# Exp weights, scan terms and sign sums re-homed among the PSUM banks of the edge loop

A Trainium2 kernel in raw Bass, reviewed for correctness before it was run.

## The reference

~~~python
import numpy as np
import jax
import jax.numpy as jnp
def _softmax(x, axis=-1):
    return jax.nn.softmax(x, axis=axis)
def _gelu(x):
    return jax.nn.gelu(x, approximate=True)
def _silu(x):
    return jax.nn.silu(x)
def _sigmoid(x):
    return jax.nn.sigmoid(x)
def _layernorm(x, axis=-1, eps=1e-05):
    m = jnp.mean(x, axis=axis, keepdims=True)
    v = jnp.var(x, axis=axis, keepdims=True)
    return (x - m) / jnp.sqrt(v + eps)
def _scatter_add(tgt, idx, src, axis=0):
    return tgt.at[idx].add(src)
def _segment_sum(src, seg, n):
    return jax.ops.segment_sum(src, seg, n)
kernel_name = 'mk_gnn_preln_d1_gnn_r8_5e6148'
def setup_inputs(seed: int=0):
    np.random.seed(seed)
    _w = jnp.asarray
    def _rec_inputs():
        import jax
        import jax.numpy as jnp
        _gk = jax.random.key(seed)
        x = -0.0005121 + 1.001 * jax.random.normal(jax.random.fold_in(_gk, 1), (12500, 32), jnp.float32)
        src = jax.random.randint(jax.random.fold_in(_gk, 2), (400000,), 0, 12500, jnp.int32)
        dst = jax.random.randint(jax.random.fold_in(_gk, 3), (400000,), 0, 12500, jnp.int32)
        _o = jnp.argsort(dst, stable=True)
        src = src[_o]
        dst = dst[_o]
        edge_attr_16 = 0.00012405 + 0.99998 * jax.random.normal(jax.random.fold_in(_gk, 11), (400000, 16), jnp.float32)
        edge_type_8 = jax.random.randint(jax.random.fold_in(_gk, 13), (400000,), 0, 8, jnp.int32)
        node_type_4 = jax.random.randint(jax.random.fold_in(_gk, 14), (12500,), 0, 4, jnp.int32)
        return (x, src, dst, edge_attr_16, edge_type_8, node_type_4)
    x, src, dst, edge_attr_16, edge_type_8, node_type_4 = _rec_inputs()
    def _L0_gnn_setup():
        import jax, jax.numpy as jnp
        import numpy as np
        N = 12500
        E = 200000
        IN = 32
        OUT = 32
        NT = 4
        ET = 8
        ETE = 16
        ED = 16
        EAE = 16
        SLOPE = 0.2
        def _lrelu(v):
            return jnp.where(v >= 0, v, SLOPE * v)
        key = jax.random.key(seed)
        ks = jax.random.split(key, 10)
        x = jax.random.normal(ks[0], (N, IN), jnp.float32)
        edge_index = jax.random.randint(ks[1], (2, E), 0, N)
        node_type = jax.random.randint(ks[2], (N,), 0, NT)
        edge_type = jax.random.randint(ks[3], (E,), 0, ET)
        edge_attr = jax.random.normal(ks[4], (E, ED), jnp.float32)
        s = 1.0 / np.sqrt(IN)
        hetero_w = jax.random.uniform(ks[5], (NT, IN, OUT), jnp.float32, -s, s)
        hetero_b = jnp.zeros((NT, OUT), jnp.float32)
        edge_type_emb = jax.random.normal(ks[6], (ET, ETE), jnp.float32)
        edge_attr_w = jax.random.normal(ks[7], (ED, EAE), jnp.float32) / np.sqrt(ED)
        att_w = jax.random.normal(ks[8], (2 * OUT + ETE + EAE, 1), jnp.float32) * 0.1
        lin_w = jax.random.normal(ks[9], (OUT + EAE, OUT), jnp.float32) / np.sqrt(OUT + EAE)
        return dict(x=x, edge_attr=edge_attr, hetero_w=hetero_w, hetero_b=hetero_b, edge_type_emb=edge_type_emb, edge_attr_w=edge_attr_w, att_w=att_w, lin_w=lin_w, edge_index=edge_index, node_type=node_type, edge_type=edge_type)
    _L0_gnn_all = _L0_gnn_setup()
    _L0_gnn_in = {k: v for k, v in _L0_gnn_all.items() if k in ('hetero_w', 'hetero_b', 'edge_type_emb', 'edge_attr_w', 'att_w', 'lin_w')}
    del _L0_gnn_all
    return {'x': x, 'src': src, 'dst': dst, 'edge_attr_16': edge_attr_16, 'edge_type_8': edge_type_8, 'node_type_4': node_type_4, 'L0_gnn_hetero_w': _L0_gnn_in['hetero_w'], 'L0_gnn_hetero_b': _L0_gnn_in['hetero_b'], 'L0_gnn_edge_type_emb': _L0_gnn_in['edge_type_emb'], 'L0_gnn_edge_attr_w': _L0_gnn_in['edge_attr_w'], 'L0_gnn_att_w': _L0_gnn_in['att_w'], 'L0_gnn_lin_w': _L0_gnn_in['lin_w']}
def reference(x, src, dst, edge_attr_16, edge_type_8, node_type_4, L0_gnn_hetero_w, L0_gnn_hetero_b, L0_gnn_edge_type_emb, L0_gnn_edge_attr_w, L0_gnn_att_w, L0_gnn_lin_w):
    import jax
    import jax.numpy as jnp
    def _L0_gnn_ref(x, edge_attr, hetero_w, hetero_b, edge_type_emb, edge_attr_w, att_w, lin_w, edge_index, node_type, edge_type):
        import jax, jax.numpy as jnp
        import numpy as np
        N = 12500
        E = 200000
        IN = 32
        OUT = 32
        NT = 4
        ET = 8
        ETE = 16
        ED = 16
        EAE = 16
        SLOPE = 0.2
        def _lrelu(v):
            return jnp.where(v >= 0, v, SLOPE * v)
        xl = jnp.einsum('ni,nio->no', x, hetero_w[node_type]) + hetero_b[node_type]
        src, dst = (edge_index[0], edge_index[1])
        ete = _lrelu(edge_type_emb[edge_type])
        eae = _lrelu(edge_attr @ edge_attr_w)
        x_i = xl[dst]
        x_j = xl[src]
        alpha = _lrelu(jnp.concatenate([x_i, x_j, ete, eae], axis=-1) @ att_w)
        amax = jax.ops.segment_max(alpha, dst, num_segments=N)
        alpha = jnp.exp(alpha - amax[dst])
        denom = jax.ops.segment_sum(alpha, dst, num_segments=N)
        alpha = alpha / (denom[dst] + 1e-16)
        msg = jnp.concatenate([x_j, eae], axis=-1) @ lin_w * alpha
        out = jax.ops.segment_sum(msg, dst, num_segments=N)
        return out
    edge_index = jnp.stack([src, dst])
    h = jnp.maximum(_layernorm(x, axis=-1), 0.0)
    x = x + _L0_gnn_ref(h, edge_attr_16, L0_gnn_hetero_w, L0_gnn_hetero_b, L0_gnn_edge_type_emb, L0_gnn_edge_attr_w, L0_gnn_att_w, L0_gnn_lin_w, edge_index, node_type_4, edge_type_8)
    return x
_drawn_inputs = setup_inputs
def setup_inputs(seed=0):
    import zlib
    import numpy as np
    out = dict(_drawn_inputs(seed))
    spreads = {'L0_gnn_hetero_b': (0.0, 0.1)}
    factors = {'L0_gnn_edge_type_emb': 4.747}
    for name, (base, spread) in spreads.items():
        noise = np.random.default_rng([zlib.crc32(name.encode()), seed]).standard_normal(out[name].shape)
        drawn = base * np.exp(spread * noise) if base else spread * noise
        out[name] = jnp.asarray(drawn.astype(out[name].dtype))
    for name, factor in factors.items():
        out[name] = (out[name] * factor).astype(out[name].dtype)
    return out
~~~

## The kernel before

This version passed the check below.

Parts that the change does not touch are left out, as marked.

~~~python
import concourse.bass as bass
from concourse import mybir
from contextlib import ExitStack
N_NODES = 12500
N_EDGES = 400000
F_IN = 32
F_EDGE = 16
N_NODE_TYPES = 4
N_EDGE_TYPES = 8
SLOPE = 0.2
P = 128
EPP = N_EDGES // P
NPP = -(-N_NODES // P)
N_PAD = P * NPP
T = 25
CHUNKS = EPP // T
U = 5
ITERS = CHUNKS // U
BLOCK = 5
BPC = T // BLOCK
N_BLOCKS = N_EDGES // BLOCK
NO_ROWS = 10
DIGITS = (98, 4, 4, 8, 8)
DIGIT_AT = (0, 98, 102, 106, 114)
KD = sum(DIGITS)
LO = 128
PICK_T = 4
PICKS = -(-T // PICK_T)
TS = (4, 3, 4, 3, 4)
TS_BEFORE = (0, 4, 7, 11, 14)
TS_ITER = sum(TS)
TSM = max(TS)
SEL = CHUNKS * TSM
G = 5
TG = T // G
YW = F_IN + 2
NG = 7
GN = NPP // NG
VW = F_IN + 1
RW = F_IN + 3
META = 2 * T + 1
BIG = 3.0e38
OUT_OF = -float(2 ** 126)
ROUND = 12582912.0
N7 = 7
NODE_ITERS = NPP // N7
WARM_UP = 14
MB = N7 * N_NODE_TYPES
def gnn_kernel(nc, x, meta, dst_rows, dst_tmajor, type_tmajor, sel_src, row_edges, row_last, edge_attr_t, node_type,
               hetero_wT, hetero_bT, edge_type_emb, edge_attr_w, att_w, lin_w, out):
    fp32, bf16, i32 = mybir.dt.float32, mybir.dt.bfloat16, mybir.dt.int32
    ALU, ACT, AX = mybir.AluOpType, mybir.ActivationFunctionType, mybir.AxisListType
    ds = bass.ds
    table_dram = nc.dram_tensor("table_dram", (N_PAD, YW), fp32, kind="Internal").ap()
    digit_dram = nc.dram_tensor("digit_dram", (len(DIGITS), CHUNKS, T * P), bf16, kind="Internal").ap()
    score_dram = nc.dram_tensor("score_dram", (N_PAD,), fp32, kind="Internal").ap()
    sel_code_dram = nc.dram_tensor("sel_code_dram", (CHUNKS, TSM * P), mybir.dt.float16, kind="Internal").ap()
    rows_dram = nc.dram_tensor("rows_dram", (N_EDGES + N_PAD * BLOCK, RW), fp32, kind="Internal").ap()
# ... lines 59 to 63 left out
    with ctx:
        def sb(name, shape, dt=fp32):
            return ctx.enter_context(nc.sbuf_tensor(name, shape, dt))
        def sem(name):
            return ctx.enter_context(nc.semaphore(name))
# ... lines 69 to 93 left out
            "p (n f) -> p n f", f=F_IN)
        h = sb("h", [P, NPP, F_IN])
        node_buf = sb("node_buf", [P, NPP * RW])
        table = node_buf[:, 0:NPP * YW].rearrange("p (n f) -> p n f", f=YW)
        def in_node_buf(at, shape, parts=P):
            size = shape[0] * shape[1]
            return node_buf[0:parts, at:at + size].rearrange("p (a b) -> p a b", b=shape[1])
        stat = sb("stat", [P, 4, NPP])
        ntype = sb("ntype", [P, NPP], i32)
        ntype_f = sb("ntype_f", [P, NPP])
        tmask = sb("tmask", [P, NPP, N_NODE_TYPES])
        hm = [sb(f"hm{k}", [P, N7, P]) for k in range(2)]
        hmask = [sb(f"hmask{k}", [P, MB]) for k in range(2)]
        hmT = [sb(f"hmT{k}", [P, N7 * P]) for k in range(2)]
        maskT = [sb(f"maskT{k}", [MB, P]) for k in range(2)]
        s_node = sb("s_node", [P, NPP])
        s_full = sb("s_full", [P, LO])
        s_rest = sb("s_rest", [P, LO])
        s_dst = sb("s_dst", [P, 3, LO], bf16)
        lo_digit = [sb(f"lo_digit{k}", [P, LO]) for k in range(3)]
        out_of = sb("out_of", [P, LO])
        row_base = sb("row_base", [P, 6])
        row_code = sb("row_code", [P, 1])
        digit_pen = sb("digit_pen", [P, 3])
        type_col = sb("type_col", [P, 1])
        type_row = sb("type_row", [P, N_EDGE_TYPES])
        dst_f = sb("dst_f", [P, EPP])
        hi_f = sb("hi_f", [P, EPP])
        dst_i = hi_f[:].bitcast(i32)
        meta_sb = [sb(f"meta{u}", [P, META], i32) for u in range(U)]
        attr_sb = [sb(f"attr{u}", [G * F_EDGE, TG * P]) for u in range(U)]
        hib_sb = [sb(f"hib{u}", [P, T * P], bf16) for u in range(U)]
        gath = [sb(f"gath{u}", [P, T, YW]) for u in range(U)]
        rows = [sb(f"rows{u}", [P, T, RW]) for u in range(U)]
        onehot = sb("onehot", [P, T * P], bf16)
        digit_i = node_buf[:, 0:EPP].bitcast(i32)
        digit_b = [onehot[:, 0:EPP], *(b[:, 0:EPP] for b in hib_sb[1:])]
        type_i = h[:].rearrange("p n f -> p (n f)")[:, 0:EPP].bitcast(i32)
        eae_s = in_node_buf(0, [2, TG * P // 2], G * F_EDGE)
        eae = in_node_buf(TG * P, [2, TG * P // 2], G * F_EDGE)
        dstc = [sb(f"dstc{u}", [P, T + 1]) for u in range(U)]
        hic = [sb(f"hic{u}", [P, BPC]) for u in range(U)]
        loc = [sb(f"loc{u}", [P, BPC]) for u in range(U)]
        sign_hi = hi_f[:, 0:BPC * P // 2].bitcast(bf16).rearrange("p (t m) -> p t m", m=P)
        sign_lo = hi_f[:, BPC * P // 2:BPC * (P + NPP) // 2].bitcast(bf16).rearrange("p (t m) -> p t m", m=NPP)
        pen = sb("pen", [P, T])
        dscore = sb("dscore", [P, T])
        msg = in_node_buf(2 * TG * P, [T, VW])
        alpha = sb("alpha", [P, T])
        mrun = sb("mrun", [P, T + 1])
        args = sb("args", [P, 2, T])
        wts = sb("wts", [P, 2, T])
        terms = in_node_buf(2 * TG * P + T * VW, [VW, T + 1])
        keep = sb("keep", [P, VW, T + 1])
        sums = sb("sums", [P, VW, T + 1])
        sel_code = sb("sel_code", [P, SEL], mybir.dt.float16)
        sel_node = sb("sel_node", [P, SEL])
        code_sb = [dst_f[:, (NG + u) * (TSM * P // 2):(NG + u + 1) * (TSM * P // 2)].bitcast(mybir.dt.float16)
                   for u in range(U)]
        sel_onehot = dst_f[:, 0:NG * TSM * P // 2].bitcast(bf16).rearrange("p (g e) -> p g e", g=NG)
        sel_mask = sb("sel_mask", [P, TSM, GN])
        sel_prod = h[:].rearrange("p n f -> p (n f)")[:, T * NPP:T * NPP + VW * GN].rearrange("p (f n) -> p f n", n=GN)
        table_group = [table[:, g * GN:(g + 1) * GN, 0:VW].rearrange("p n f -> p f n") for g in range(NG)]
        part_rest = [b[:].rearrange("p a b -> p (a b)")[:, 0:VW * GN].rearrange("p (f n) -> p f n", n=GN)
                     for b in (*rows, *hm)]
        def part_of(k, g):
            return parts[:, k, g, :].rearrange("p (f n) -> p f n", n=GN)
        last_in_buf = [(buf.rearrange("p (n j f) -> p n j f", j=BLOCK, f=RW), n) for buf, n in (
            *((b[:].bitcast(fp32)[:, 0:9 * BLOCK * RW], 9) for b in hib_sb),
            (dst_f[:, 0:17 * BLOCK * RW], 17), (hi_f[:, 0:17 * BLOCK * RW], 17),
            (node_buf[:, 0:19 * BLOCK * RW], 19))][::-1]
        last_at = [sum(n for _, n in last_in_buf[0:k]) for k in range(len(last_in_buf) + 1)]
        is_node = hm[0][:].rearrange("p a b -> p (a b)")[:, 0:NPP * (BLOCK + 1)].rearrange("p (n j) -> p n j", j=BLOCK + 1)
        is_last = hm[1][:].rearrange("p a b -> p (a b)")[:, 0:NPP * BLOCK].rearrange("p (n j) -> p n j", j=BLOCK)
        no_rows = gath[0][:].rearrange("p a b -> p (a b)")[:, 0:NO_ROWS * RW].rearrange("p (n f) -> p n f", f=RW)
        sel_tmp = [h[:].rearrange("p n f -> p (n f)")[:, k * 2 * SEL:(k + 1) * 2 * SEL] for k in range(3)]
        differ = sb("differ", [P, P], bf16)
        sign_sums = sb("sign_sums", [P, NPP])
        sign_parts = sb("sign_parts", [P, 3, NPP], bf16)
        cnt = sb("cnt", [P, NPP])
        pos = sb("pos", [P, NPP], i32)
        redge_i = sb("redge_i", [P, 4], i32)
        redge = sb("redge", [P, 4])
        rlast_i = sb("rlast_i", [P, P], i32)
        rlast = sb("rlast", [P, P])
        head = sb("head", [P, 8])
        head_idx = sb("head_idx", [P, 2], i32)
        own = sb("own", [P, RW])
        tails = sb("tails", [P, RW])
        contrib = sb("contrib", [P, P])
        mtail = sb("mtail", [P, P])
        wtail = sb("wtail", [P, P])
        wtailT = sb("wtailT", [P, P])
        fix = sb("fix", [P, 4])
        joined = sb("joined", [P, RW])
        scale = sb("scale", [P, 2, NPP])
        falls = sb("falls", [P, 2])
        unsorted = sb("unsorted", [P, 1])
        unsorted_i = sb("unsorted_i", [P, 1], i32)
        before_me = sb("before_me", [P, P])
        tile_rows = sb("tile_rows", [P, RW])
        next_row = sb("next_row", [P, 2])
        mg = sb("mg", [P, 8])
        merge_idx = sb("merge_idx", [P, 2], i32)
        def bank(name, n=1):
            return ctx.enter_context(nc.psum_tensor(name, [P, n, 512], fp32))
        ps_attr = bank("ps_attr", 2)
        ps_msg = bank("ps_msg", 2)
        ps_pick = bank("ps_pick", 2)
        ps_misc = bank("ps_misc", 2)
        ps_sel = ps_misc
        ps_signs = ps_msg[:, 1, 2 * G * VW:2 * G * VW + NPP]
        ps_hmT = [ps_attr, ps_pick]
        weights_in = sem("weights_in")
        zeroed = sem("zeroed")
        diag_in = sem("diag_in")
        x_in = sem("x_in")
        dst_in = sem("dst_in")
        consts = sem("consts")
        dve_step = sem("dve_step")
        signs_ready = sem("signs_ready")
        signs_mm = sem("signs_mm")
        signs_summed = sem("signs_summed")
        places_ready = sem("places_ready")
        sign_parts_ready = sem("sign_parts_ready")
        differ_mm = sem("differ_mm")
        node_w_mm = sem("node_w_mm")
        node_w_sb = sem("node_w_sb")
        node_b7_ready = sem("node_b7_ready")
        maskT_sb = sem("maskT_sb")
        head_counted = sem("head_counted")
        var_ready = sem("var_ready")
        dev_ready = sem("dev_ready")
        zeros_ready = sem("zeros_ready")
        hm_ready = sem("hm_ready")
        hmT_mm = sem("hmT_mm")
        hmT_sb = sem("hmT_sb")
        tab_mm = sem("tab_mm")
        tab_sb = sem("tab_sb")
        table_out = sem("table_out")
        digit_ready = sem("digit_ready")
        digits_out = sem("digits_out")
        type_in = sem("type_in")
        s_node_ready = sem("s_node_ready")
        s_node_out = sem("s_node_out")
        s_full_in = sem("s_full_in")
        s_parts = sem("s_parts")
        sel_in = sem("sel_in")
        codes_ready = sem("codes_ready")
        codes_out = sem("codes_out")
        code_in = [sem(f"code_in{u}") for u in range(U)]
        sel_first_ready = sem("sel_first_ready")
        sel_onehot_ready = sem("sel_onehot_ready")
        part_copied = sem("part_copied")
        rest_ready = sem("rest_ready")
        parts_ready = sem("parts_ready")
        sel_mm = sem("sel_mm")
        sel_read = sem("sel_read")
        gather_turns = sem("gather_turns")
        meta_in = [sem(f"meta_in{u}") for u in range(U)]
        attr_in = [sem(f"attr_in{u}") for u in range(U)]
        hib_in = [sem(f"hib_in{u}") for u in range(U)]
        gathered = [sem(f"gathered{u}") for u in range(U)]
# ... lines 257 to 260 left out
        msg_mm = sem("msg_mm")
        msg_added = sem("msg_added")
        onehot_ready = sem("onehot_ready")
        pick_mm = sem("pick_mm")
        picked = sem("picked")
        args_ready = sem("args_ready")
        exp_done = sem("exp_done")
        keep_ready = sem("keep_ready")
        sums_ready = sem("sums_ready")
        rows_sums = sem("rows_sums")
        head_idx_ready = sem("head_idx_ready")
# ... lines 272 to 305 left out
        out_done = sem("out_done")
        def count(n):
            return n + 1
        def selected(i, u):
# ... lines 310 to 318 left out
        def _(sp):
# ... lines 320 to 374 left out
            with sp.Fori(1, ITERS) as i:
                for u in range(U):
                    sp.wait_ge(sums_ready, count(i * U + u + 1 - U))
                    sp.dma_start(meta_sb[u][:], meta[:, ds(i * U + u, 1), :].rearrange("p a m -> p (a m)")).then_inc(
                        meta_in[u], 16)
# ... lines 380 to 384 left out
            flag = is_unsorted(sp)
            sp.wait_ge(sel_mm, count(ITERS * TS_ITER))
            sp.dma_start(x_sb, x).then_inc(x_in, 16)
            with sp.If(flag < 1):
# ... lines 389 to 462 left out
                        buf[:, n, :, :].rearrange("p j f -> p (j f)"), None, row_blocks,
                        bass.IndirectOffsetOnAxis(ap=pos[:, last_at[k] + n:last_at[k] + n + 1], axis=0)).then_inc(
                        last_in[k], 16)
        @block.scalar
        def _(act):
            start_at_one(act, hmT_sb, rows_sums, *stored)
            act.wait_ge(node_rows_ready, 1)
            act.dma_start(node_rows.rearrange("p (a n) f -> p a (n f)", n=NO_ROWS),
                          no_rows.rearrange("p n f -> p (n f)").unsqueeze(1).broadcast_to(
                              [P, NPP * BLOCK // NO_ROWS, NO_ROWS * RW])).then_inc(node_rows_out, 16)
            act.wait_ge(node_w_mm, 1)
            nc.scalar.copy(node_w[:], ps_misc[:, 0, 0:YW])
            nc.scalar.copy(node_b[:], ps_misc[0:MB, 0, YW:2 * YW]).then_inc(node_w_sb, 1)
            act.wait_ge(var_ready, 1)
            nc.scalar.sqrt(stat[:, 3, :], stat[:, 2, :]).then_inc(dev_ready, 1)
            with act.Fori(0, NODE_ITERS // 2) as i:
                for k in range(2):
                    n = i * 2 + k
                    act.wait_ge(hmT_mm, n + 1)
                    act.wait_ge(tab_mm, n + 1)
                    for b, w in enumerate((4 * P, 3 * P)):
                        last = nc.scalar.copy(hmT[k][:, b * 4 * P:b * 4 * P + w], ps_hmT[k][:, b, 0:w])
                    last.then_inc(hmT_sb, 1)
            act.wait_ge(tab_sb, NODE_ITERS + 2)
            for g in range(NG):
                nc.scalar.copy(part_of(0, g), table_group[g]).then_inc(part_copied, 1)
            for g in range(NG):
                act.wait_ge(rest_ready, g + 1)
                nc.scalar.copy(part_of(1, g), part_rest[g]).then_inc(part_copied, 1)
            for g in range(NG):
                act.wait_ge(rest_ready, NG + g + 1)
                last = nc.scalar.copy(part_of(2, g), part_rest[g])
            last.then_inc(parts_ready, 1)
            act.wait_ge(parts_ready, 1)
            act.wait_ge(head_counted, 1)
            act.wait_ge(table_out, 16)
            def scale_attr(c):
                act.wait_ge(attr_mm, c + 1)
                act.wait_ge(eae_ready, count(c))
                nc.scalar.mul(eae_s, ps_attr[0:G * F_EDGE, :, 0:TG * P // 2], SLOPE).then_inc(eae_scaled, 1)
            def chunk(i, u, final):
                c = i * U + u
                act.wait_ge(places_ready, c + 1)
                act.wait_ge(signs_mm, count(c))
                for t in range(BPC):
                    nc.scalar.activation(sign_hi[:, t, :], half128[:], ACT.Sign, bias=hic[u][:, t:t + 1],
                                         scale=-1.0)
                    last = nc.scalar.activation(sign_lo[:, t, :], half128[:, 0:NPP], ACT.Sign,
                                                bias=loc[u][:, t:t + 1], scale=-1.0)
                last.then_inc(signs_ready, 1)
                act.wait_ge(args_ready, c + 1)
                nc.scalar.activation(wts[:], args[:], ACT.Exp).then_inc(exp_done, 1)
                act.wait_ge(stored[u], i * 16 + 1)
                nc.scalar.copy(rows[u][:, :, VW], mrun[:, 1:T + 1])
                nc.scalar.copy(rows[u][:, :, VW + 1], dstc[u][:, 1:T + 1])
                act.wait_ge(exp_done, c + 1)
                act.wait_ge(sums_ready, count(c))
                nc.scalar.copy(keep[:, :, 1:T + 1], wts[:, 1:2, :].broadcast_to([P, VW, T])).then_inc(
                    keep_ready, 1)
                if not final:
                    scale_attr(c + 1)
                act.wait_ge(sums_ready, count(c + 1))
                nc.scalar.copy(rows[u][:, :, 0:VW], sums[:, :, 1:T + 1].rearrange("p f t -> p t f")).then_inc(
                    rows_sums, 1)
                act.wait_ge(rows_sums, count(c + 1))
                act.dma_start(rows_pm[:, ds(c * T, T), :], rows[u][:]).then_inc(stored[u], 16)
            scale_attr(0)
            with act.Fori(0, ITERS - 1) as i:
                for u in range(U):
                    chunk(i, u, False)
            for u in range(U):
                chunk(ITERS - 1, u, u == U - 1)
            flag = is_unsorted(act)
            with act.If(flag < 1):
                act.wait_ge(targs_ready, 1)
                nc.scalar.activation(wtail[:], mtail[:], ACT.Exp)
                nc.scalar.activation(fix[:, 2:3], fix[:, 1:2], ACT.Exp).then_inc(texp_done, 1)
            with act.If(flag >= 1):
                with act.Fori(0, EPP) as t:
                    act.wait_ge(merge_args, t + 1)
                    nc.scalar.activation(wtail[:], mtail[:], ACT.Exp)
                    nc.scalar.activation(fix[:, 2:3], fix[:, 1:2], ACT.Exp).then_inc(merge_exp, 1)
        @block.tensor
        def _(pe):
            pe.sem_inc(tab_mm, 2)
            start_at_one(pe, pick_mm, msg_mm, sel_mm, signs_mm)
            pe.wait_ge(weights_in, 9 * 16)
            nc.tensor.matmul(ps_misc[:, 0, 0:YW], het_wT[:], scores_w[:], start=True, stop=True)
            pe.wait_ge(node_b7_ready, 1)
            nc.tensor.matmul(ps_misc[0:MB, 0, YW:2 * YW], het_bT7[:].rearrange("f a b -> f (a b)"), scores_w[:],
                             start=True, stop=True).then_inc(node_w_mm, 1)
            pe.wait_ge(consts, 2)
            pe.wait_ge(node_w_sb, 1)
            pe.wait_ge(node_b7_ready, 2)
            def transposes(n, k):
                pe.wait_ge(hm_ready, n + 1)
                if not isinstance(n, int) or n:
                    pe.wait_ge(hmT_sb, n)
                    pe.wait_ge(maskT_sb, n)
                nc.tensor.transpose(ps_msg[0:MB, k, 0:P], hmask[k][:], ident[:])
                for j in range(N7):
                    last = nc.tensor.transpose(ps_hmT[k][:, j // 4, j % 4 * P:(j % 4 + 1) * P], hm[k][:, j, :],
                                               ident[:])
                last.then_inc(hmT_mm, 1)
            def products(n, k):
                pe.wait_ge(hmT_sb, count(n + 1))
                pe.wait_ge(maskT_sb, count(n + 1))
                pe.wait_ge(tab_sb, n + 1)
                nc.tensor.matmul(ps_misc[:, k, 0:N7 * YW], maskT[k][:], node_b7[:].rearrange("p a b -> p (a b)"),
# ... lines 572 to 582 left out
            with pe.Fori(0, NODE_ITERS // 2 - 1) as i:
                transposes(i * 2 + 1, 1)
                products(i * 2, 0)
                transposes(i * 2 + 2, 0)
                products(i * 2 + 1, 1)
            transposes(NODE_ITERS - 1, 1)
            products(NODE_ITERS - 2, 0)
            products(NODE_ITERS - 1, 1)
            pe.wait_ge(falls_ready, 1)
            nc.tensor.matmul(ps_misc[:, 0, 0:1], before_me[:], falls[:, 0:1], start=True, stop=True).then_inc(
                falls_mm, 1)
            pe.wait_ge(s_parts, 1)
            pe.wait_ge(diag_in, 3 * G * 16)
            def select(i, u, j):
                pe.wait_ge(sel_onehot_ready if j else sel_first_ready, i * U + u + 1)
                pe.wait_ge(sel_read, count(selected(i, u) + (j - 1 if j > 1 else 0)))
                for g in range(NG):
                    for k in range(3):
                        last = nc.tensor.matmul(ps_sel[:, j % 2, 0:VW * GN], sel_onehot[:, g, j * P:(j + 1) * P],
                                                parts[:, k, g, :], start=(g == 0 and k == 0),
                                                stop=(g == NG - 1 and k == 2))
                last.then_inc(sel_mm, 1)
            def dst_scores(c, g):
                pe.wait_ge(onehot_ready, c + 1)
                pe.wait_ge(picked, count(c * PICKS + (g - 1 if g else 0)))
                for t in range(g * PICK_T, min(T, (g + 1) * PICK_T)):
                    j = t - g * PICK_T
                    for k in range(3):
                        last = nc.tensor.matmul(ps_pick[:, g % 2, j * LO:(j + 1) * LO],
                                                onehot[0:KD, t * P:(t + 1) * P], s_dst[0:KD, k, :],
                                                start=(k == 0), stop=(k == 2))
                last.then_inc(pick_mm, 1)
            def attr_product(i, u):
                pe.wait_ge(attr_in[u], (i + 1) * 16)
                for b in range(2):
                    last = nc.tensor.matmul(ps_attr[0:G * F_EDGE, b, 0:TG * P // 2], attr_w[:],
                                            attr_sb[u][:, b * (TG * P // 2):(b + 1) * (TG * P // 2)],
                                            start=True, stop=True)
                last.then_inc(attr_mm, 1)
            def chunk(i, u, final):
                c = i * U + u
                after = (i if u < U - 1 else i + 1, (u + 1) % U)
                dst_scores(c, 0)
                dst_scores(c, 1)
                if not final:
                    select(*after, 0)
                dst_scores(c, 2)
                dst_scores(c, 3)
                pe.wait_ge(eae_ready, count(c + 1))
                if not final:
                    attr_product(*after)
                pe.wait_ge(msg_added, count(c))
                pe.wait_ge(signs_summed, count(c + 1))
                eae_flat = eae.rearrange("k a b -> k (a b)")
                for g in range(TG):
                    last = nc.tensor.matmul(ps_msg[:, g // 3, g % 3 * G * VW:(g % 3 + 1) * G * VW],
                                            eae_flat[:, g * P:(g + 1) * P], msg_w[:], start=True, stop=True)
                last.then_inc(msg_mm, 1)
                for g in range(4, PICKS):
                    dst_scores(c, g)
                if not final:
                    select(*after, 1)
                    select(*after, 2)
                pe.wait_ge(signs_ready, c + 1)
                pe.wait_ge(msg_added, count(c + 1))
                for t in range(BPC):
                    last = nc.tensor.matmul(ps_signs, sign_hi[:, t, :], sign_lo[:, t, :], start=(t == 0),
                                            stop=(t == BPC - 1))
                last.then_inc(signs_mm, 1)
                if not final:
                    for j in range(3, TS[after[1]]):
                        select(*after, j)
            attr_product(0, 0)
            pe.wait_ge(parts_ready, 1)
            for j in range(TS[0]):
                select(0, 0, j)
            with pe.Fori(0, ITERS - 1) as i:
                for u in range(U):
                    chunk(i, u, False)
            for u in range(U):
                chunk(ITERS - 1, u, u == U - 1)
            pe.wait_ge(sign_parts_ready, 1)
            for k in range(3):
                last = nc.tensor.matmul(ps_misc[:, 1, 0:NPP], differ[:], sign_parts[:, k, :], start=(k == 0),
                                        stop=(k == 2))
            last.then_inc(differ_mm, 1)
            flag = is_unsorted(pe)
            with pe.If(flag < 1):
                pe.wait_ge(tails_in, 16)
                pe.wait_ge(head_idx_ready, 1)
                nc.tensor.transpose(ps_misc[:, 0, 0:P], mtail[:], ident[:]).then_inc(mtail_mm, 1)
                pe.wait_ge(texp_done, 1)
                nc.tensor.transpose(ps_misc[:, 0, P:2 * P], wtail[:], ident[:]).then_inc(wtailT_mm, 1)
                pe.wait_ge(wtailT_sb, 1)
                nc.tensor.matmul(ps_misc[:, 0, 2 * P:2 * P + VW], wtailT[:], tails[:, 0:VW], start=True,
                                 stop=True).then_inc(tsum_mm, 1)
            with pe.If(flag >= 1):
                with pe.Fori(0, EPP) as t:
                    pe.wait_ge(merge_keys, t + 1)
                    nc.tensor.transpose(ps_misc[:, 0, 0:P], mtail[:], ident[:])
                    nc.tensor.transpose(ps_misc[:, 0, P:2 * P], contrib[:], ident[:]).then_inc(merge_keys_mm, 1)
                    pe.wait_ge(merge_exp, t + 1)
                    nc.tensor.transpose(ps_misc[:, 1, 0:P], wtail[:], ident[:]).then_inc(merge_wT_mm, 1)
# ... lines 686 to 689 left out
        def _(dve):
            v = nc.vector
            dve.sem_inc(tab_sb, 2)
            start_at_one(dve, maskT_sb, eae_ready, signs_summed, picked, msg_added, sums_ready, sel_read)
            steps = [0]
            def done(ins, at=0):
# ... lines 696 to 733 left out
            v.memset(no_rows[:, :, VW + 1:RW], -1.0).then_inc(node_rows_ready, 1)
            v.memset(ps_signs, 0.0)
            done(v.memset(mrun[:], 0.0))
            dve.wait_ge(weights_in, 9 * 16)
# ... lines 738 to 769 left out
            def from_psum(n, k):
                dve.wait_ge(hmT_mm, n + 1)
                dve.wait_ge(tab_mm, n + 1)
                v.tensor_copy(maskT[k][:], ps_msg[0:MB, k, 0:P]).then_inc(maskT_sb, 1)
            def table_rows(n, k):
                dve.wait_ge(tab_mm, n + 3)
# ... lines 776 to 892 left out
            def select_first(i, u):
                c = i * U + u
                dve.wait_ge(code_in[u], (i + 1) * 16)
                if not isinstance(c, int) or c:
                    dve.wait_ge(sel_mm, count(selected(i, u) - TS[u - 1] + 1))
                select_onehots(u, slice(0, P), sel_first_ready)
            def select_others(i, u):
                c = i * U + u
                dve.wait_ge(sel_mm, count(selected(i, u)))
                select_onehots(u, slice(P, TS[u] * P), sel_onehot_ready)
                return step(v.tensor_tensor(sel_mask[:], sel_node[:, ds(c * TSM, TSM)].unsqueeze(2).broadcast_to(
                    [P, TSM, GN]), free98[:, 0:GN].unsqueeze(1).broadcast_to([P, TSM, GN]), ALU.is_equal))
            def take_product(i, u, j):
                dve.wait_ge(sel_mm, count(selected(i, u) + j + 1))
                v.tensor_tensor(sel_prod, ps_sel[:, j % 2, 0:VW * GN].rearrange("p (f n) -> p f n", n=GN),
                                sel_mask[:, j:j + 1, :].broadcast_to([P, VW, GN]), ALU.mult).then_inc(sel_read, 1)
            def take_sum(i, u, j):
                dve.wait_ge(sel_read, count(selected(i, u) + j + 1))
                return step(v.tensor_reduce(gath[u][:, T - 1 - j, 0:VW], sel_prod, AX.X, ALU.add))
            def picks(c, g):
                dve.wait_ge(pick_mm, count(c * PICKS + g + 1))
                tiles = slice(g * PICK_T, min(T, (g + 1) * PICK_T))
                n = tiles.stop - tiles.start
                v.tensor_reduce(dscore[:, tiles], ps_pick[:, g % 2, 0:n * LO].rearrange("p (t m) -> p t m", m=LO),
                                AX.X, ALU.max).then_inc(picked, 1)
            def sum_signs(c):
                dve.wait_ge(signs_mm, count(c))
                dve.wait_ge(signs_summed, count(c))
                v.tensor_tensor(sign_sums[:], sign_sums[:], ps_signs, ALU.add).then_inc(signs_summed, 1)
            def dst_onehot(i, u):
                dve.wait_ge(hib_in[u], (i + 1) * 16 * len(DIGITS))
                v.tensor_scalar(onehot[0:KD, :], hib_sb[u][0:KD, :], row_code[0:KD, :], None, ALU.is_equal).then_inc(
                    onehot_ready, 1)
            def chunk(i, u, at, final):
# ... lines 927 to 934 left out
                dve.wait_ge(eae_scaled, c + 1)
                dve.wait_ge(msg_mm, count(c))
                v.tensor_tensor(eae, eae_s, ps_attr[0:G * F_EDGE, :, 0:TG * P // 2], ALU.max).then_inc(
                    eae_ready, 1)
                if not final:
# ... lines 940 to 951 left out
                dve.wait_ge(gathered[u], (i + 1) * (16 * (T - TS[u])))
                dve.wait_ge(msg_mm, count(c + 1))
                v.tensor_tensor(msg[:, 0:3 * G, :], gath[u][:, 0:3 * G, 0:VW],
                                ps_msg[:, 0, 0:3 * G * VW].rearrange("p (t f) -> p t f", f=VW), ALU.add)
                v.tensor_tensor(msg[:, 3 * G:T, :], gath[u][:, 3 * G:T, 0:VW],
                                ps_msg[:, 1, 0:2 * G * VW].rearrange("p (t f) -> p t f", f=VW),
                                ALU.add).then_inc(msg_added, 1)
                step(v.tensor_copy(mrun[:, 0:1], mrun[:, T:T + 1]))
                dve.wait_ge(msg_added, count(c + 1))
                dve.wait_ge(picked, count((c + 1) * PICKS))
                k = step(v.tensor_tensor(alpha[:], msg[:, :, F_IN], dscore[:], ALU.add))
                if not final:
# ... lines 964 to 972 left out
                need(k, at)
                k = step(v.tensor_tensor(args[:, 1, :], mrun[:, 0:T], pen[:], ALU.add))
                v.tensor_tensor(args[:, 0, :], alpha[:], mrun[:, 1:T + 1], ALU.subtract)
                need(k, at)
                v.tensor_tensor(args[:, 1, :], args[:, 1, :], mrun[:, 1:T + 1], ALU.subtract).then_inc(
                    args_ready, 1)
                if not final:
                    place(1, *after, at)
                dve.wait_ge(sums_ready, count(c))
                v.tensor_copy(terms[:, :, 0:1], sums[:, :, T:T + 1])
                if not final:
                    place(2, *after, at)
                if not final:
                    take_product(*after, 2)
                if not final:
                    place(3, *after, at)
                dve.wait_ge(exp_done, c + 1)
                v.tensor_copy(terms[:, F_IN, 1:T + 1], wts[:, 0, :])
                k = step(v.tensor_tensor(terms[:, 0:F_IN, 1:T + 1].rearrange("p f t -> p t f"), msg[:, :, 0:F_IN],
                                         wts[:, 0, :].unsqueeze(2).broadcast_to([P, T, F_IN]), ALU.mult))
                if not final:
                    k_take = take_sum(*after, 2)
                dve.wait_ge(keep_ready, c + 1)
                dve.wait_ge(rows_sums, count(c))
                need(k, at)
                v.tensor_tensor_scan(sums[:].rearrange("p f t -> p (f t)"), keep[:].rearrange("p f t -> p (f t)"),
                                     terms.rearrange("p f t -> p (f t)"), 0.0, ALU.mult,
                                     ALU.add).then_inc(sums_ready, 1)
                if not final:
                    for j in range(3, TS[after[1]]):
# ... lines 1003 to 1014 left out
            STEPS = U * 12 + TS_ITER
# ... lines 1016 to 1022 left out
            sum_signs(CHUNKS)
            dve.wait_ge(signs_summed, count(CHUNKS + 1))
            done(v.tensor_copy(sign_parts[:, 0, :], sign_sums[:]))
            done(v.tensor_tensor(cnt[:], sign_sums[:], sign_parts[:, 0, :], ALU.subtract))
# ... lines 1027 to 1060 left out
            with dve.If(flag >= 1):
# ... lines 1062 to 1064 left out
                STEPS = 14
# ... lines 1066 to 1125 left out
def kernel(x, src, dst, edge_attr_16, edge_type_8, node_type_4, L0_gnn_hetero_w, L0_gnn_hetero_b,
# ... lines 1127 to 1139 left out
    row_edges = np.stack([rows[:, 0], rows[:, -1], np.concatenate([none, rows[:-1, -1]]),
                          np.concatenate([rows[1:, 0], none])], axis=1)
    attr = np.asarray(edge_attr_16).reshape(P, CHUNKS, TG, G, F_EDGE).transpose(3, 4, 1, 2, 0)
    sel = src.reshape(P, CHUNKS, T)[:, :, :T - 1 - TSM:-1]
    arrays = {
# ... lines 1145 to 1151 left out
        "row_last_in": rows[:, -1],
        "edge_attr_t_in": attr.reshape(G * F_EDGE, CHUNKS, TG * P),
        "node_type_in": np.concatenate([node_type, np.zeros((pad,), node_type.dtype)]).reshape(P, NPP),
        "hetero_wT_in": np.asarray(L0_gnn_hetero_w).transpose(2, 0, 1).reshape(F_IN, N_NODE_TYPES * F_IN),
# ... lines 1156 to 1161 left out
    nc = bacc.Bacc("TRN2", target_bir_lowering=False, num_devices=1)
    args = []
    for name in list(arrays):
        arrays[name] = np.ascontiguousarray(arrays[name])
        args.append(nc.dram_tensor(name, arrays[name].shape, mybir.dt.from_np(arrays[name].dtype),
                                   kind="ExternalInput").ap())
    out = nc.dram_tensor("out_dram", (P, NPP, F_IN), mybir.dt.float32, kind="ExternalOutput").ap()
    gnn_kernel(nc, *args, out)
    result = run_bass_kernel_spmd(nc, [arrays], core_ids=[0])
    return result.results[0]["out_dram"].reshape(N_PAD, F_IN)[:N_NODES]
~~~

## The change

The change takes two per-chunk work buffers out of SBUF. The Exp results `wts` go into the unused columns of `ps_attr` bank 0, and the scan input `terms` is laid over the two `ps_msg` banks once the message products there have been consumed. To free the `ps_msg` banks, `ps_signs` moves to the spare columns of `ps_attr` bank 1. The PE now waits for the previous chunk's scan (`sums_ready`) instead of `msg_added` before it writes new messages, because the scan is the last reader of `terms`.

~~~diff
--- before.py
+++ after.py
@@ -141,10 +141,8 @@
         msg = in_node_buf(2 * TG * P, [T, VW])
         alpha = sb("alpha", [P, T])
         mrun = sb("mrun", [P, T + 1])
         args = sb("args", [P, 2, T])
-        wts = sb("wts", [P, 2, T])
-        terms = in_node_buf(2 * TG * P + T * VW, [VW, T + 1])
         keep = sb("keep", [P, VW, T + 1])
         sums = sb("sums", [P, VW, T + 1])
         sel_code = sb("sel_code", [P, SEL], mybir.dt.float16)
         sel_node = sb("sel_node", [P, SEL])
@@ -201,9 +199,11 @@
         ps_msg = bank("ps_msg", 2)
         ps_pick = bank("ps_pick", 2)
         ps_misc = bank("ps_misc", 2)
         ps_sel = ps_misc
-        ps_signs = ps_msg[:, 1, 2 * G * VW:2 * G * VW + NPP]
+        ps_signs = ps_attr[:, 1, TG * P // 2:TG * P // 2 + NPP]
+        wts = ps_attr[:, 0, TG * P // 2:TG * P // 2 + 2 * T].rearrange("p (a b) -> p a b", a=2)
+        terms = ps_msg[:].rearrange("p a b -> p (a b)")[:, 0:VW * (T + 1)].rearrange("p (f t) -> p f t", f=VW)
         ps_hmT = [ps_attr, ps_pick]
         weights_in = sem("weights_in")
         zeroed = sem("zeroed")
         diag_in = sem("diag_in")
@@ -510,9 +510,9 @@
                     last = nc.scalar.activation(sign_lo[:, t, :], half128[:, 0:NPP], ACT.Sign,
                                                 bias=loc[u][:, t:t + 1], scale=-1.0)
                 last.then_inc(signs_ready, 1)
                 act.wait_ge(args_ready, c + 1)
-                nc.scalar.activation(wts[:], args[:], ACT.Exp).then_inc(exp_done, 1)
+                nc.scalar.activation(wts, args[:], ACT.Exp).then_inc(exp_done, 1)
                 act.wait_ge(stored[u], i * 16 + 1)
                 nc.scalar.copy(rows[u][:, :, VW], mrun[:, 1:T + 1])
                 nc.scalar.copy(rows[u][:, :, VW + 1], dstc[u][:, 1:T + 1])
                 act.wait_ge(exp_done, c + 1)
@@ -630,9 +630,9 @@
                 dst_scores(c, 3)
                 pe.wait_ge(eae_ready, count(c + 1))
                 if not final:
                     attr_product(*after)
-                pe.wait_ge(msg_added, count(c))
+                pe.wait_ge(sums_ready, count(c))
                 pe.wait_ge(signs_summed, count(c + 1))
                 eae_flat = eae.rearrange("k a b -> k (a b)")
                 for g in range(TG):
                     last = nc.tensor.matmul(ps_msg[:, g // 3, g % 3 * G * VW:(g % 3 + 1) * G * VW],
~~~

## The check

The check is the build for the chip, then a run in the instruction-level simulator with its race detector on. The run must end, and the outputs must be finite and agree with the reference within bounds. The ways it can end:

A. it passes
B. a data race: two accesses to the same memory (SBUF, PSUM or DRAM) that nothing orders, a PSUM bank conflict among them
C. a semaphore race: a wait that different increments can meet, or an increment or clear that is not ordered with a wait and can change what the wait sees
D. deadlock or hang: instructions wait on each other for ever, whether the build finds the cycle, the simulator stops, or the run times out
E. NaN or inf turns up in an output or on the way
F. wrong values: finite, but they differ from the reference by more than the check allows
G. a read of memory that was never written or still holds another tile's data, or an access out of bounds
H. the build refuses the kernel: no space, an operand or instruction that the hardware rules do not allow, or a check of the builder such as low-precision accumulation
I. the chip stops the program with an error

## The review, before the run

**Layout.** `TG * P // 2` is 320.
- Attribute products fill columns 0:320 of both `ps_attr` banks, partitions 0:80.
- `wts` is bank 0, 320:370, and `ps_signs` is bank 1, 320:418. Both fit in 512 columns.
- `terms` needs 33 × 26 = 858 columns, so it covers `ps_msg` bank 0 and 346 columns of bank 1.

**Found safe**
- `terms` against the next messages: `pe.wait_ge(sums_ready, count(c))` holds `msg_mm` until scan c-1 has read `terms`. The sign matmuls no longer touch `ps_msg`.
- `wts` against `attr_product`: Exp(c) waits for `args_ready`, which follows `msg_mm`(c), which PE issues after `attr_product(*after)`. The next attribute product waits for `eae_ready`(c+1). In DVE order that follows the scan, which waited for `keep_ready`.
- PSUM operands: the product, the scan and the sign add each take one PSUM input, and all are fp32.
- Accumulation: the five sign matmuls are consecutive on PE. Their `start` clears only bits, and attribute products never accumulate.
- Deadlock: the new wait needs only scan c-1, which `eae_ready`(c) already implies.

**`ps_attr` bank 1, the least trusted place.** The old code put waits between accesses to disjoint columns of one bank. The `msg_added, count(c + 1)` wait preceded the sign matmuls, and `signs_summed, count(c + 1)` preceded the message matmuls. Those were bank guards, since 0:330 and 330:428 do not overlap. The Trainium skill's PSUM page says two engines may not use one bank and quadrant at once, whatever the columns.

The sign matmuls now share a bank with the attribute products, but the guards did not follow:
- PE `signs`(c) waits for `signs_ready` and `msg_added`(c). ACT's `scale_attr(c + 1)` reads both `ps_attr` banks after `attr_mm` c+2, `eae_ready`(c) and its own Exp and keep steps.
- ACT's next wait that covers `signs_mm`(c) is at the top of chunk c+1, after `scale_attr(c + 1)`. In the other direction, nothing PE waits on says that `scale_attr(c + 1)` has finished. A PE write and an ACT read of bank 1, partitions 0:80, are therefore unordered, from chunk 0 onward.
- `attr_product(*after)` in chunk c writes bank 1 after `eae_ready`(c) but before `pe.wait_ge(signs_summed, count(c + 1))`. If `sum_signs(c)` runs after the `eae` op, DVE reads `ps_signs` while PE writes that bank. The placement of the old wait suggests this order.

**`ps_attr` bank 0.** After `exp_done`, ACT copies `wts[:, 1:2, :]` into `keep` while DVE reads `wts[:, 0, :]` for `terms`. No semaphore separates them. `scale_attr(c + 1)` can also overlap those DVE reads. The skill counts read against read as a collision; whether this detector does is unknown.

**Initial zeros.** `v.memset(ps_signs, 0.0)` runs before the node stage so that `sum_signs(0)` adds nothing.
- `ps_hmT = [ps_attr, ps_pick]`, and the transposes with j = 4..6 write `ps_attr` bank 1, columns 0:384. The old location, `ps_msg` 330:428, was outside the mask transposes at 0:128.
- Now columns 320:384 keep node features from the last even iteration, and the first attribute product writes only 0:320.
- `sum_signs(0)` would add finite garbage to 64 of the 98 columns of `sign_sums`, which feeds `cnt` and `pos`. This is a second, independent fault. It appears in the output comparison, or as a bad gather index, after the detector has already seen the bank accesses.

**Order of failure.** The race detector runs inside the simulation and meets the unordered bank accesses in the first chunks, before outputs are compared. If it worked only on bytes, wrong values would come first.

Chances: A 3, B 71, C 2, D 1, E 1, F 17, G 2, H 2, I 1.
Forecast: B

## The result

The version failed with a data race.

~~~text
PsumBankConflict: PSUM bank conflict (core 0): DVE READ(ps_attr) and the earlier Activation READ(ps_attr) both use PSUM bank 1, partitions 0-31, and nothing orders them: the earlier instruction is Activation instruction #54 and engine DVE is only synchronized with Activation instructions through #53. Two engines may not access one 2048-byte PSUM bank within the same 32-partition quadrant at the same time, reads included and whether or not their bytes overlap (here partitions 0-79 on Activation and 0-127 on DVE): the bank is one single-ported RAM per partition and the hardware does not arbitrate. On trn2 the NEFF runs to completion and NRT reports TRAINIUM_NC_ERROR_TYPE_PSUM_COLLISION (NRT_EXEC_COMPLETED_WITH_ERR, code 1004), a colliding read can return corrupted data and a colliding Activation or DVE write is mostly dropped; measured for every pairing of a PE write, an Activation read or write and a DVE read or write in one block, clean across quadrants and across banks. Order the two with a semaphore wait, or put them on different banks. (neuron-cc's scheduler fences such pairs, in a pass concourse does not run; Tile serializes the accesses to each PSUM bank.)
Prior Instruction I-1233 : ACT Activation wait:S[eae_ready]>=1 out=[dt.float32@node_buf_set:[[3430, 80], [1, 640]]] in=[dt.float32@ps_attr_set:[[1024, 80], [512, 2], [1, 320]], 0, 0.2, 0] func=ActivationFunctionType.Identity  update:S[eae_scaled]++1
Current Instruction I-4203 : DVE TensorTensor wait:S[signs_summed]>=R[DVE_tmp_4199] out=[dt.float32@sign_sums_set:[[98, 128], [1, 98]]] in=[dt.float32@sign_sums_set:[[98, 128], [1, 98]], dt.float32@ps_attr_set+832:[[1024, 128], [1, 98]]] op=AluOpType.add  update:S[signs_summed]++1
~~~

## The repair

A later version passed the same check. Against the failing version:

~~~diff
--- before.py
+++ after.py
@@ -136,18 +136,19 @@
         loc = [sb(f"loc{u}", [P, BPC]) for u in range(U)]
         sign_hi = hi_f[:, 0:BPC * P // 2].bitcast(bf16).rearrange("p (t m) -> p t m", m=P)
         sign_lo = hi_f[:, BPC * P // 2:BPC * (P + NPP) // 2].bitcast(bf16).rearrange("p (t m) -> p t m", m=NPP)
         pen = sb("pen", [P, T])
         dscore = sb("dscore", [P, T])
         msg = in_node_buf(2 * TG * P, [T, VW])
         alpha = sb("alpha", [P, T])
         mrun = sb("mrun", [P, T + 1])
         args = sb("args", [P, 2, T])
+        wts = sb("wts", [P, 2, T])
         keep = sb("keep", [P, VW, T + 1])
         sums = sb("sums", [P, VW, T + 1])
         sel_code = sb("sel_code", [P, SEL], mybir.dt.float16)
         sel_node = sb("sel_node", [P, SEL])
         code_sb = [dst_f[:, (NG + u) * (TSM * P // 2):(NG + u + 1) * (TSM * P // 2)].bitcast(mybir.dt.float16)
                    for u in range(U)]
         sel_onehot = dst_f[:, 0:NG * TSM * P // 2].bitcast(bf16).rearrange("p (g e) -> p g e", g=NG)
         sel_mask = sb("sel_mask", [P, TSM, GN])
         sel_prod = h[:].rearrange("p n f -> p (n f)")[:, T * NPP:T * NPP + VW * GN].rearrange("p (f n) -> p f n", n=GN)
@@ -194,21 +195,20 @@
         mg = sb("mg", [P, 8])
         merge_idx = sb("merge_idx", [P, 2], i32)
         def bank(name, n=1):
             return ctx.enter_context(nc.psum_tensor(name, [P, n, 512], fp32))
         ps_attr = bank("ps_attr", 2)
         ps_msg = bank("ps_msg", 2)
         ps_pick = bank("ps_pick", 2)
         ps_misc = bank("ps_misc", 2)
         ps_sel = ps_misc
-        ps_signs = ps_attr[:, 1, TG * P // 2:TG * P // 2 + NPP]
-        wts = ps_attr[:, 0, TG * P // 2:TG * P // 2 + 2 * T].rearrange("p (a b) -> p a b", a=2)
         terms = ps_msg[:].rearrange("p a b -> p (a b)")[:, 0:VW * (T + 1)].rearrange("p (f t) -> p f t", f=VW)
+        ps_signs = ps_msg[:, 1, VW * (T + 1) - 512:VW * (T + 1) - 512 + NPP]
         ps_hmT = [ps_attr, ps_pick]
         weights_in = sem("weights_in")
         zeroed = sem("zeroed")
         diag_in = sem("diag_in")
         x_in = sem("x_in")
         dst_in = sem("dst_in")
         consts = sem("consts")
         dve_step = sem("dve_step")
         signs_ready = sem("signs_ready")
@@ -505,19 +505,19 @@
                 act.wait_ge(places_ready, c + 1)
                 act.wait_ge(signs_mm, count(c))
                 for t in range(BPC):
                     nc.scalar.activation(sign_hi[:, t, :], half128[:], ACT.Sign, bias=hic[u][:, t:t + 1],
                                          scale=-1.0)
                     last = nc.scalar.activation(sign_lo[:, t, :], half128[:, 0:NPP], ACT.Sign,
                                                 bias=loc[u][:, t:t + 1], scale=-1.0)
                 last.then_inc(signs_ready, 1)
                 act.wait_ge(args_ready, c + 1)
-                nc.scalar.activation(wts, args[:], ACT.Exp).then_inc(exp_done, 1)
+                nc.scalar.activation(wts[:], args[:], ACT.Exp).then_inc(exp_done, 1)
                 act.wait_ge(stored[u], i * 16 + 1)
                 nc.scalar.copy(rows[u][:, :, VW], mrun[:, 1:T + 1])
                 nc.scalar.copy(rows[u][:, :, VW + 1], dstc[u][:, 1:T + 1])
                 act.wait_ge(exp_done, c + 1)
                 act.wait_ge(sums_ready, count(c))
                 nc.scalar.copy(keep[:, :, 1:T + 1], wts[:, 1:2, :].broadcast_to([P, VW, T])).then_inc(
                     keep_ready, 1)
                 if not final:
                     scale_attr(c + 1)
@@ -637,27 +637,27 @@
                 for g in range(TG):
                     last = nc.tensor.matmul(ps_msg[:, g // 3, g % 3 * G * VW:(g % 3 + 1) * G * VW],
                                             eae_flat[:, g * P:(g + 1) * P], msg_w[:], start=True, stop=True)
                 last.then_inc(msg_mm, 1)
                 for g in range(4, PICKS):
                     dst_scores(c, g)
                 if not final:
                     select(*after, 1)
                     select(*after, 2)
+                if not final:
+                    for j in range(3, TS[after[1]]):
+                        select(*after, j)
                 pe.wait_ge(signs_ready, c + 1)
-                pe.wait_ge(msg_added, count(c + 1))
+                pe.wait_ge(sums_ready, count(c + 1))
                 for t in range(BPC):
                     last = nc.tensor.matmul(ps_signs, sign_hi[:, t, :], sign_lo[:, t, :], start=(t == 0),
                                             stop=(t == BPC - 1))
                 last.then_inc(signs_mm, 1)
-                if not final:
-                    for j in range(3, TS[after[1]]):
-                        select(*after, j)
             attr_product(0, 0)
             pe.wait_ge(parts_ready, 1)
             for j in range(TS[0]):
                 select(0, 0, j)
             with pe.Fori(0, ITERS - 1) as i:
                 for u in range(U):
                     chunk(i, u, False)
             for u in range(U):
                 chunk(ITERS - 1, u, u == U - 1)
@@ -990,19 +990,19 @@
                 v.tensor_copy(terms[:, F_IN, 1:T + 1], wts[:, 0, :])
                 k = step(v.tensor_tensor(terms[:, 0:F_IN, 1:T + 1].rearrange("p f t -> p t f"), msg[:, :, 0:F_IN],
                                          wts[:, 0, :].unsqueeze(2).broadcast_to([P, T, F_IN]), ALU.mult))
                 if not final:
                     k_take = take_sum(*after, 2)
                 dve.wait_ge(keep_ready, c + 1)
                 dve.wait_ge(rows_sums, count(c))
                 need(k, at)
                 v.tensor_tensor_scan(sums[:].rearrange("p f t -> p (f t)"), keep[:].rearrange("p f t -> p (f t)"),
-                                     terms.rearrange("p f t -> p (f t)"), 0.0, ALU.mult,
+                                     ps_msg[:].rearrange("p a b -> p (a b)")[:, 0:VW * (T + 1)], 0.0, ALU.mult,
                                      ALU.add).then_inc(sums_ready, 1)
                 if not final:
                     for j in range(3, TS[after[1]]):
                         need(k_take, at)
                         take_product(*after, j)
                         k_take = take_sum(*after, j)
             dve.wait_ge(table_out, 16)
             select_first(0, 0)
             need(select_others(0, 0), 0)
~~~

## Which parts matter

Each of these was run through the same check:

- the repair without its part at lines 999 to 999 (from `terms.rearrange("p f t -> p (f t)"), 0.0, ALU.mult,`) of the failing version: passed the check
- the repair without its part at lines 646 to 647 (from `pe.wait_ge(signs_ready, c + 1)`) of the failing version: failed with a data race ("PsumBankConflict: PSUM bank conflict (core 0): DVE WRITE(ps_msg) and the earlier PE WRITE(ps_msg) both use PSUM bank 3, partitions 0-31, and nothing orders them: the earlier instruction is PE instruction #477 and engine DVE is only synchronized with PE instructions through #451. Two engines may not access one 2048-byte PSUM bank within the same 32-partition quadrant at the same time, reads included and whether or not their bytes overlap (here partitions 0-127 on PE and 0-127 on DVE): the bank is one single-ported RAM per partition and the hardware does n")
- the repair without its part at lines 652 to 654 (from `if not final:`) of the failing version: failed with a data race ("PsumBankConflict: PSUM bank conflict (core 0): PE WRITE(ps_misc) and the earlier DVE READ(ps_misc) both use PSUM bank 7, partitions 0-31, and nothing orders them: the earlier instruction is DVE instruction #307 and engine PE is only synchronized with DVE instructions through #306. Two engines may not access one 2048-byte PSUM bank within the same 32-partition quadrant at the same time, reads included and whether or not their bytes overlap (here partitions 0-127 on DVE and 0-127 on PE): the bank is one single-ported RAM per partition and the hardware does")
- only the part of the repair at lines 145 to 145 (from `keep = sb("keep", [P, VW, T + 1])`) of the failing version: failed with a data race, as before
- only the part of the repair at lines 514 to 514 (from `nc.scalar.activation(wts, args[:], ACT.Exp).then_inc(exp_done, 1)`) of the failing version: failed with a data race, as before
- only the part of the repair at lines 646 to 647 (from `pe.wait_ge(signs_ready, c + 1)`) of the failing version: failed with a data race, as before

## Why

The fault is the new address of the sign accumulator:

`ps_signs = ps_attr[:, 1, TG * P // 2:TG * P // 2 + NPP]`

`TG * P // 2` is 320, so it occupies columns 320:418 of `ps_attr` bank 1. In the tool's text this is offset 832 = 512 + 320. `scale_attr` reads columns 0:320 of both `ps_attr` banks. The bytes are disjoint, but the bank and its quadrants are shared.

**The two instructions.** The earlier one is on ACT: scale 0.2, `ps_attr` input, wait `eae_ready>=1`. Since `count(0)` is 1, it is `scale_attr(0)`, called before ACT's loop. The later one is `sum_signs` on DVE, with a register wait, so it sits in the loop.

It must be in chunk 0, ahead of `dve.wait_ge(eae_scaled, c + 1)`. Past that wait, DVE would already be synchronised with `scale_attr(0)`, the first increment of `eae_scaled`. The call itself is in lines left out.

**Why nothing orders them.** For c = 0, `sum_signs` waits for `signs_mm` and `signs_summed` at 1. Both are in the `start_at_one` lists, so they hold from the start. `scale_attr(0)` waits for `attr_mm` at 1 and for `eae_ready`, which also starts at 1. Neither waits for the other. Before the change this was harmless: `sum_signs` read `ps_msg`, which ACT does not touch in the chunks.

**What the repair does.**
- It puts `ps_signs` in `ps_msg` bank 1, columns 346:444, just past `terms` (858 − 512 = 346). This alone removes the reported pair, because the repair adds no wait between ACT and DVE there. It is a real cure: the accesses no longer share a bank. No run isolates this line.
- `sums_ready, count(c + 1)` before the sign matmuls follows from that move, since `terms` fills part of the same bank until the scan has read it. Without the part at 646–647, PE and DVE writes conflict on bank 3. That part alone fails as before.
- `wts` returns to SBUF. ACT's `keep` copy and DVE's `terms` products both read `wts` with nothing between them, and the message counts reads against reads. In PSUM it would probably conflict next (not run). The parts at 145 and 514 alone fail as before, but prove little: the later `wts = ps_attr[...]` still binds the name, and `ps_signs` is still in `ps_attr`.
- The scan operand at 999 is irrelevant. The repair passes without it.

**Reading the run without 652–654.** That variant keeps the old selects while the repair's moved copy is also present, so each `select(*after, 3)` is issued twice. The duplicate writes bank 7 (`j % 2` = 1) while DVE may be reading it. The run shows that the old copy must go if the new one is added. It does not show that the selects had to move. Leaving them after the sign matmuls, in one copy, is not run.

The part at 646–647 seems to include the inserted select loop, since it starts at the unchanged `signs_ready` line. Its removal therefore probably drops those selects too. The bank 3 conflict still fits the old `msg_added` wait, which lets the sign matmuls run beside the `terms` writes.

**Not settled.** Other conflicts in the failing version were not reached. The sign matmuls of chunk c against `scale_attr(c + 1)` look unordered. The zeros from `v.memset(ps_signs, 0.0)` also look spoilt: the transposes into `ps_hmT[0]` write columns 0:384 of bank 1, hence 320:384 of the accumulator. The new address, 346:444 of `ps_msg`, is clear of the mask transposes at 0:128. No run tested either suspicion.

## On a chip

It can fail there too, when the two reads overlap in time; no chip run is shown. The tool message and the Trainium skill's PSUM page both say that ScalarE and VectorE reads of one bank and quadrant raise `PSUM_COLLISION` (status 1004) even at disjoint columns, and that colliding reads can return wrong data, here in the eae terms or the sign sums.

## The review in hindsight

The letter and the cause were right. The useful step was to see that the old waits had also guarded the bank, and that "the guards did not follow" when `ps_signs` joined the attribute products in `ps_attr` bank 1. Those guards ordered PE and DVE, though; the reported pair is ACT and DVE.

The exact pair was not named. The review set PE sign matmuls against ACT's `scale_attr(c + 1)`, and `sum_signs` against PE's `attr_product`. It never set `sum_signs` against `scale_attr`, although it named both as readers of that bank. Their visible waits do not order the two: at c = 0 all of them except `attr_mm` are met by `start_at_one`, and `attr_mm` comes from PE. DVE's own `eae_scaled` wait would have ordered them had the call come after it, and the call site is in lines left out, so the pair could be suspected but not proved.

One step went the wrong way: "If `sum_signs(c)` runs after the `eae` op ... The placement of the old wait suggests this order." The failure shows that in chunk 0 it runs before the `eae_scaled` wait, and so before the `eae` op. The call site was in lines left out, and the review stated this as a condition.

It also wrote, of reads against reads, "whether this detector does is unknown". The message settles that: "reads included". The suspicion about `wts` in bank 0 deserves more weight for it, though that case was not run. The point about the overwritten zeros follows from the printed code but was never reached.

## What to carry to other kernels

When a PSUM buffer moves into the spare columns of another bank, list every engine that touches any column of the new bank and find the semaphore that orders each pair, two reads on different engines included. Waits that guarded the old bank do not move with the buffer. Check the first trip separately, because semaphores that start at one let through waits that order things later. When a repair moves a block of code, a run that undoes only the deletion tests a duplicated block, not the old order.
